# A change to a kernel

A Trainium2 kernel in Tile for eight cores. Each change is traced through the code before it is run; then its result is given, and at the end why.

## The inputs

From the reference program:

~~~python
kernel_name = 'mk_flamingo_gated_d1_seqx_r2_3cc987'
~~~

The reference program's inputs, by name, type and shape, before any split over the cores:

~~~text
x: bfloat16 [8, 512, 1024]
ctx_2048: bfloat16 [8, 512, 1024]
g_xattn: bfloat16 [1]
g_ffn: bfloat16 [1]
L0_xattn_time_decay: bfloat16 [1024]
L0_xattn_time_first: bfloat16 [1024]
L0_ffn_w1: bfloat16 [4096, 1024]
L0_ffn_b1: bfloat16 [4096]
L0_ffn_w2: bfloat16 [1024, 4096]
L0_ffn_b2: bfloat16 [1024]
~~~

## The kernel

This version passes the check below. Parts that the changes do not touch are left out, as marked.

~~~python
import math
from contextlib import ExitStack
from concourse import bass, mybir
from concourse.libnrt import PhysicalAddress, get_dma_mask_from_physical, logical_to_physical_core_id
from concourse.masks import make_identity
F = mybir.dt.float32
FR = mybir.dt.float32r
B = mybir.dt.bfloat16
H = mybir.dt.float16
ACT = mybir.ActivationFunctionType
OP = mybir.AluOpType
AX = mybir.AxisListType.X
ENG = mybir.EngineType
EIGHT = ("core_a", "core_b", "hbm")
GROUPS = [list(range(8))]
MAGIC = 1536.0
# ... lines 17 to 26 left out
def kernel(tc, ins, outs):
    nc = tc.nc
    with nc.allow_low_precision(reason="float32r, fp16 and bf16 intermediates"):
        with tc.manual_schedule(engines={ENG.PE, ENG.DVE, ENG.Activation}):
            _body(tc, nc, ins, outs[0])
def _body(tc, nc, ins, out):
# ... lines 33 to 35 left out
    with ExitStack() as st:
        P = st.enter_context(tc.sbuf_pool(name="persist", bufs=1))
        PB = st.enter_context(tc.sbuf_pool(name="pb", bufs=2))
        PS = st.enter_context(tc.psum_pool(name="ps", bufs=2))
        def bank(shape, dt, name, tag):
            return PS.tile(shape, dt, name=name, tag=tag)
        st1 = ExitStack()
        S1 = st1.enter_context(tc.sbuf_pool(name="s1", bufs=1, side="right"))
# ... lines 44 to 50 stand in the diff
        b2b = P.tile([128, 1024], B, name="b2b")
        for a in (0, 2, 1, 3):
            sy.dma_start(out=x[:, a, :], in_=x_in[a * 128 : (a + 1) * 128, :])
        sy.dma_start(out=gb[:, 0:1], in_=ins["g_xattn"][:].partition_broadcast(128))
        sy.dma_start(out=gb[:, 1:2], in_=ins["g_ffn"][:].partition_broadcast(128))
        sy.dma_start(out=pack[0:32, :], in_=ins["L0_ffn_b1"].rearrange("(a p) -> a p", p=128))
        sy.dma_start(out=pack[32:40, :], in_=ins["L0_xattn_time_decay"].rearrange("(a p) -> a p", p=128))
        sy.dma_start(out=pack[40:48, :], in_=ins["L0_xattn_time_first"].rearrange("(a p) -> a p", p=128))
        sy.dma_start(out=w1[:, 0, :], in_=w1_in[0:128, :])
        sy.dma_start(out=ctx[:], in_=c_in.rearrange("(a p) c -> p a c", p=128))
        sy.dma_start(out=w1[:, 1:4, :], in_=w1_in[128:512, :].rearrange("(a p) c -> p a c", p=128))
        own = (sy.partition_id() // 4) * 2048
        sy.dma_start(out=w2[:, 0:2048], in_=w2_in[:, bass.ds(own, 2048)])
        sy.dma_start(out=w2[:, 2048:4096], in_=w2_in[:, bass.ds(2048 - own, 2048)])
        sy.dma_start(out=b2b[:], in_=ins["L0_ffn_b2"][:].partition_broadcast(128))
        idf = P.tile([128, 128], F, name="idf")
        make_identity(nc, idf[:])
        onf = P.tile([128, 128], F, name="onf")
        g.memset(onf[:], 1.0)
        cst = P.tile([128, 4], F, name="cst")
# ... lines 71 to 78 stand in the diff
        mnb = S1.tile([128, 128], B, name="mnb")
        wrm = S1.tile([128, 512], B, name="wrm")
# ... lines 81 to 86 stand in the diff
        v.memset(wrm[:], 0.0)
        dif = S1.tile([128, 129], B, name="dif")
        g.memset(dif[:], 0.0)
        g.affine_select(out=dif[:], in_=dif[:], compare_op=OP.not_equal, fill=1.0, base=0,
                        pattern=[[-1, 129]], channel_multiplier=1)
        g.affine_select(out=dif[:], in_=dif[:], compare_op=OP.not_equal, fill=-1.0, base=1,
                        pattern=[[-1, 129]], channel_multiplier=1)
        S = S1.tile([128, 8, 513], F, name="S")
        g.memset(S[:, :, 0:1], NEG)
        gg = S1.tile([128, 4, 513], F, name="gg")
        g.memset(gg[:, :, 0:1], 0.0)
        def warm(n, tag, after=False, src=wrm):
            if after:
                v.memset(wrm[:, 0:2], 0.0)
            wp = bank([128, 512], F, "wp", tag)
            for i in range(n):
                pe.matmul(wp[:], idb[:], src[:, 0:512], start=True, stop=True, skip_group_check=True)
        th = P.tile([128, 2], F, name="th")
        ngr = S1.tile([128, 128], FR, name="ngr")
        gih = S1.tile([128, 128], H, name="gih")
        s.preload_act_table_set("sigmoid_and_others")
        prm = P.tile([128, 48], F, name="prm")
        b1c, uc = prm[:, 0:32], prm[:, 40:48]
        wc = P.tile([128, 8], F, name="wc")
        ew = P.tile([128, 8], F, name="ew")
# ... lines 112 to 117 left out
        def bn(a):
# ... lines 119 to 121 left out
            v.tensor_scalar(ve[:, a : a + 1], mv[:, a, 1:2], 0.0, 1e-5, OP.max, OP.add)
        def rstd(a, n):
            s.activation(rs[:, a : a + n], ve[:, a : a + n], ACT.Ln)
            s.activation(rs[:, a : a + n], rs[:, a : a + n], ACT.Exp, scale=-0.5)
        def nmean(eng, a, n=1):
            eng.scalar_tensor_tensor(nm[:, a : a + n], mv[:, a : a + n, 0], -1.0, rs[:, a : a + n], OP.mult, OP.mult)
        s.activation(xn[:, 2], x[:, 2], ACT.Identity, accum_out=stats[:, 2, 0, 0:1])
        s.activation(xn[:, 2], x[:, 2], ACT.Square, accum_out=stats[:, 2, 0, 1:2])
        bn(0)
        g.tensor_tensor(rs[:, 0:1], ve[:, 0:1], cst[:, 1:2], OP.pow)
        g.tensor_scalar(nm[:, 0:1], mv[:, 0, 0:1], rs[:, 0:1], -1.0, OP.mult, OP.mult)
        g.tensor_scalar(xn[:, 0], x[:, 0], rs[:, 0:1], nm[:, 0:1], OP.mult, OP.add)
# ... lines 134 to 141 left out
        v.scalar_tensor_tensor(mv[:, 2, 1:2], stats[:, 2, 0, 1:2], 1.0 / 1024, stats[:, 2, 0, 2:3], OP.mult, OP.subtract)
        v.bn_aggr(mv[:, 3, :], stats[:, 3].rearrange("p j c -> p (j c)"))
        g.tensor_scalar(nm[:, 1:2], mv[:, 1, 0:1], rs[:, 1:2], -1.0, OP.mult, OP.mult)
        g.tensor_scalar(xn[:, 1], x[:, 1], rs[:, 1:2], nm[:, 1:2], OP.mult, OP.add)
        v.tensor_scalar(ve[:, 2:4], mv[:, 2:4, 1], 0.0, 1e-5, OP.max, OP.add)
        rstd(2, 2)
        pk = bank([128, 48], B, "pk", "st")
        pe.transpose(pk[:], pack[:], idb[0:48, 0:48])
        v.tensor_copy(prm[:], pk[:])
        nmean(v, 2)
        s.activation(xn[:, 2, 0:640], x[:, 2, 0:640], ACT.Identity, bias=nm[:, 2:3], scale=rs[:, 2:3])
        v.tensor_scalar(xn[:, 3], x[:, 3], mv[:, 3, 0:1], rs[:, 3:4], OP.subtract, OP.mult)
        v.tensor_scalar(xn[:, 2, 640:1024], x[:, 2, 640:1024], mv[:, 2, 0:1], rs[:, 2:3], OP.subtract, OP.mult)
        s.activation(wc[:], prm[:, 32:40], ACT.Exp)
# ... lines 156 to 163 stand in the diff
            v.tensor_reduce(sw[:, a, 0:1], w1[:, a, :], AX, OP.max, apply_absolute_value=True)
            v.tensor_scalar(sw[:, a, 0:1], sw[:, a, 0:1], 1.0 / QMAX, 1e-8, OP.mult, OP.max)
            v.reciprocal(sw[:, a, 1:2], sw[:, a, 0:1])
            wq[a] = q = PB.tile([128, 1024], H, name="q")
# ... lines 168 to 190 stand in the diff
                s.activation(wt[:], wq.pop(a)[:], ACT.Identity, bias=cst[:, 2:3])
# ... lines 192 to 203 stand in the diff
                          start=(a == 0), stop=(a == 3 and not more), skip_group_check=True)
        nkm = S1.tile([128, 8], F, name="nkm")
        nbs = S1.tile([128, 8], F, name="nbs")
        bg = S1.tile([128, 8], F, name="bg")
        eks, kps = {}, {}
        def kmat(c):
            kps[c] = kp = bank([128, 512], F, "kp", ("k", "k", "st")[c % 3])
# ... lines 211 to 213 left out
        def km(c):
            kp = kps.pop(c)
            v.tensor_reduce(nkm[:, c : c + 1], kp[:], AX, OP.max, negate=True)
            ek = R1.tile([128, 512], F, name="ek", bufs=4)
            s.activation(ek[:], kp[:], ACT.Exp, bias=nkm[:, c : c + 1])
            s.copy(kview(c).bitcast(F), kp[:].rearrange("p (a f) -> p a f", a=4))
            eks[c] = ek
        def sscan(c):
            v.tensor_tensor_scan(S[:, c, 1:513], ew[:, c : c + 1].to_broadcast([128, 512]), eks.pop(c)[:], 0.0,
                                 OP.mult, OP.add)
        def ln(c):
            s.activation(S[:, c, 1:513], S[:, c, 1:513], ACT.Ln, scale=float(2.0**28))
        sss, dvs, xps, dps, pps, sqs, stat, es = {}, {}, {}, {}, {}, {}, {}, {}
        x1 = P.tile([128, 8, 512], FR, name="x1")
        def dpm(c):
            g.tensor_tensor(kview(c).bitcast(F), kview(c).bitcast(F),
                            S[:, c, 0:512].rearrange("p (a f) -> p a f", a=4), OP.subtract)
        def gates(c):
            dp = kview(c).bitcast(F)
            gc = gg[:, c % 4, 1:513].rearrange("p (a f) -> p a f", a=4)
            s.activation(gc, dp, ACT.Sigmoid, bias=bg[:, c : c + 1], scale=-1.0)
            sss[c] = R1.tile([128, 512], F, name="ss", bufs=4)
            s.activation(sss[c][:].rearrange("p (a f) -> p a f", a=4), dp, ACT.Sigmoid, bias=nbs[:, c : c + 1], scale=-1.0)
        def dvm(c):
            dvs[c] = dv = bank([128, 512], F, "dv", "dv")
            for a in range(4):
                n = 129 if a < 3 else 128
                pe.matmul(dv[:, a * 128 : a * 128 + n], ctx[:, a, c * 128 : (c + 1) * 128], dif[:, 0:n],
                          start=(a == 0), stop=(a == 3), skip_group_check=True)
        def xpm(c):
            xps[c] = xp = bank([128, 512], F, "xp", ("xp", "xp", "k", "k")[c % 4])
            n = 0
            for a in range(4):
                for lhs, rhs in ((x, idb), (ctx, gih)):
                    pe.matmul(xp[:, a * 128 : (a + 1) * 128], lhs[:, a, c * 128 : (c + 1) * 128], rhs[:],
                              start=(n == 0), stop=False, skip_group_check=True)
                    n += 1
        def escan(c):
            es[c] = e = R1.tile([128, 512], F, name="e", bufs=3)
            v.tensor_tensor_scan(e[:], gg[:, c % 4, 0:512], dvs.pop(c)[:], 0.0, OP.mult, OP.add)
        def ppm(c):
            pps[c] = pp = R1.tile([128, 512], FR, name="pp")
            eng = g if c in POOL_PP else v
            eng.tensor_tensor(pp[:], es.pop(c)[:], sss.pop(c)[:], OP.mult)
        def xfm(c):
            pe.matmul(xps[c][:], ngr[:], pps.pop(c)[:], start=False, stop=True, skip_group_check=True)
        def x1c(c):
            xp = xps.pop(c)
            sqs[c] = sq = R1.tile([128, 512], B, name="sq", bufs=4)
            s.copy(x1[:, c], xp[:])
            if c in (4, 5, 7):
                s.activation(sq[:], xp[:], ACT.Square)
# ... lines 266 to 269 left out
        def stats2(c):
            if c == 0:
                stat[0] = bank([128, 512], F, "sm", "st")
                stat[1] = bank([128, 512], F, "sq_ps", "st")
            pe.matmul(stat[0][:], mnr[:], x1[:, c], start=(c == 0), stop=(c == 7), skip_group_check=True)
            pe.matmul(stat[1][:], mnb[:], sqs.pop(c)[:], start=(c == 0), stop=(c == 7), skip_group_check=True)
        POOL_PP = (2, 5)
        v.tensor_scalar(gih[:], idf[:], th[:, 0:1], None, OP.mult)
        v.tensor_scalar(ngr[:], idf[:], th[:, 0:1], -1.0, OP.mult, OP.mult)
# ... lines 279 to 281 left out
        for c in range(8):
# ... lines 283 to 295 left out
            if c == 6:
                warm(3, "st", True)
        warm(3, "st", True)
        sscan(7)
        ln(7)
        v.scalar_tensor_tensor(nbs[:], uc, C28, nkm[:], OP.add, OP.add)
        v.scalar_tensor_tensor(bg[:], wc[:], C28, nkm[:], OP.add, OP.add)
        v.tensor_scalar(nbs[:], nbs[:], -1.0, None, OP.mult)
        v.tensor_scalar(bg[:], bg[:], -1.0, None, OP.mult)
        warm(8, "st", True)
        w1_scale(0)
        s.preload_act_table_set("sigmoid_and_others")
        dpm(7)
        for i in range(9):
            if i < 8:
                gates(i)
            if 3 <= i < 8:
                x1c(i - 3)
            if i < 8:
                escan(i)
            if 1 <= i < 7:
                dvm(i + 1)
# ... lines 318 to 323 stand in the diff
            if i == 1:
                q_clamp(0)
            if i >= 6:
                stats2(i - 4)
        ZT = ("xp", "xp", "dv", "dv", "k", "st", "k", "st")
        zs = {}
        def z_a(c):
# ... lines 331 to 345 stand in the diff
        nmr = S1.tile([1, 512], FR, name="nmr")
        s.activation(m2[:], stat[0][:], ACT.Square)
        s.preload_act_table_set("natural_log_exp_and_others")
# ... lines 349 to 355 stand in the diff
        def absz(c):
            if c == 3 or c >= 5:
                z_a(c)
            pe.matmul(zs[c][:], onr[0:1, :], nmr[:], start=False, stop=True, skip_group_check=True)
            azs[c] = az = R1.tile([128, 512], F, name="az", tag="ek", bufs=4)
            s.activation(az[:], zs[c][:], ACT.Abs)
        s.activation(rst[:], rst[:], ACT.Ln)
        s.activation(rst[:], rst[:], ACT.Exp, scale=-0.5)
        absz(0)
        absz(1)
        for c in range(8):
            if c >= 2:
                absz(c)
            az = azs.pop(c)
            v.tensor_tensor_reduce(az[:], az[:], rst[:], 1.0, 0.0, OP.mult, OP.max, am[:, c : c + 1])
        z0 = R1.tile([128, 512], F, name="z0", tag="e", bufs=3)
        s.copy(z0[:], zs[4][:])
        zc = {4: z0}
        for c in (7, 6, 5):
# ... lines 375 to 380 stand in the diff
            bp = bank([128, 128], F, "bp", tag)
# ... lines 382 to 388 stand in the diff
            v.tensor_reduce(sc[:, 0:1], al[:].rearrange("p r f -> p (r f)"), AX, OP.max)
            v.tensor_scalar(sc[:, 0:1], sc[:, 0:1], 1.0 / QMAX, 1e-8, OP.mult, OP.max)
            v.reciprocal(sc[:, 1:2], sc[:, 0:1])
            return sc
        def xhm(c):
# ... lines 394 to 408 stand in the diff
                s.activation(t, xh[:, c : c + n], ACT.Identity, bias=cst[:, 0:1], scale=sx[:, 1:2])
            else:
                eng.tensor_scalar(t, xh[:, c : c + n], sx[:, 1:2], MAGIC, OP.mult, OP.add)
            return t, c, n
        def xq_b(t, c, n):
# ... lines 414 to 467 stand in the diff
        WX = S2.tile([128, 2, 8, 8, 128], B, name="WX")
        xb = [S2.tile([128, 1024], B, name=f"xb{a}") for a in range(3)]
        def w2_part(a):
            v.tensor_reduce(sw2[:, a : a + 1], w2[:, a * 1024 : (a + 1) * 1024], AX, OP.max, apply_absolute_value=True)
        def w2_scale():
            v.tensor_reduce(sw2[:, 4:5], sw2[:, 0:4], AX, OP.max)
            v.tensor_scalar(sw2[:, 4:5], sw2[:, 4:5], 1.0 / QMAX, 1e-8, OP.mult, OP.max)
            v.reciprocal(sw2[:, 5:6], sw2[:, 4:5])
        rows = {}
        def w2_dg():
            rows[0] = dg = P.tile([128, 128], F, name="dg", tag="dg")
            v.tensor_scalar(dg[:], idf[:], sw2[:, 4:5], None, OP.mult)
        def w2_row(tag):
            rows[1] = bp = bank([128, 128], F, "bp", tag)
            pe.matmul(bp[:], onf[:], rows[0][:], start=True, stop=True)
# ... lines 483 to 492 stand in the diff
            if a < 2:
                wt, dst = q_evac(4 + a, a == 0), WD[:, a]
# ... lines 495 to 501 stand in the diff
        def xbt(n, tag):
            a, j = n // 2, n % 2
            if len(xb) == a:
                xb.append(PB.tile([128, 1024], B, name=f"xb{a}", tag="q"))
            xt[n] = tp = bank([128, 4, 128], FR, "tpx", tag)
            for c in range(4):
                pe.transpose(tp[:, c], x1[:, j * 4 + c, a * 128 : (a + 1) * 128], idr[:])
        def xbc(n, dve=False):
            a, j = n // 2, n % 2
            dst, src = xb[a][:, j * 512 : (j + 1) * 512], xt.pop(n)[:].bitcast(F).rearrange("p c f -> p (c f)")
            if dve:
# ... lines 513 to 644 stand in the diff
        EE = P.tile([128, 4, 4, 128], F, name="EE", tag="w2")
        E = [EE[:, n] for n in range(4)]
        X1 = P.tile([128, 2, 4, 8, 128], B, name="X1", tag="x1")
        pieces = [(0, 512, 512), (1, 512, 512), (2, 0, 512), (3, 0, 512)]
        pieces += [(a, c, 256) for a in (2, 3) for c in (512, 768)] + [(a, c, 256) for a in (0, 1) for c in (0, 256)]
        own_out, evs = {}, {}
        def ev_tile(pool, tag, ns):
            e = pool.tile([128, 8 * sum(pieces[n][2] for n in ns)], B, name="ev", tag=tag)
# ... lines 653 to 666 left out
        h16 = {}
        def qa(eng, a, t, k, r0=0, n=4):
            src = HT[a][:, k * 4 + r0 : k * 4 + r0 + n, t * 256 : (t + 1) * 256]
            h16[a, t, k, r0] = d = R2.tile([128, 4, 256], H, name="h16", bufs=3)[:, 0:n]
            if eng is s:
                s.activation(d, src, ACT.Identity, bias=cst[:, 0:1], scale=sh[:, 1:2])
            else:
                v.tensor_scalar(d, src, sh[:, 1:2], MAGIC, OP.mult, OP.add)
        def qb(a, t, k, r0=0, n=4):
            d = h16[a, t, k, r0]
            v.tensor_scalar(d, d, MAGIC - QMAX, MAGIC + QMAX, OP.max, OP.min)
        def qc(a, t, k, r0=0, n=4):
            v.tensor_scalar(A(a, t, k)[:, r0 : r0 + n], h16.pop((a, t, k, r0)), MAGIC, None, OP.subtract)
        KK = [(a, rr) for a in range(4) for rr in range(4)]
        def step(ps, lhs, rhs, j, a, rr, start, stop, cols=slice(0, 4)):
            it = rr * 4 + a
            pe.matmul(ps[:], lhs(a)[:, rr, j * 128 : (j + 1) * 128], rhs(it // 8)[:, cols, it % 8, :],
                      start=start, stop=stop, skip_group_check=True)
        def product(pss, lhs, rhs, start=True, stop=True, js=(0, 1), cols=slice(0, 4), inter=False):
            seq = [(j, kk) for kk in KK for j in js] if inter else [(j, kk) for j in js for kk in KK]
            for j, (a, rr) in seq:
                step(pss[j], lhs, rhs, j, a, rr, start and (a, rr) == (0, 0), stop and (a, rr) == (3, 3), cols)
        def r4(ps):
            return ps[:].rearrange("p (r f) -> p r f", f=128)
        def fin(n, ps, add=None):
            a, h0, w = pieces[n]
            nb, b0 = w // 128, h0 // 128
            fr = frow[:, b0 : b0 + nb, :]
            tmp = PB.tile([128, 4, 128], F, name="tmp", tag="wt")[:, 0:nb]
            o = own_out[n].rearrange("p (r f) -> p r f", f=128)
            xr = xb[a][:, h0 : h0 + w].rearrange("p (r f) -> p r f", f=128)
            if add is not None:
                v.tensor_tensor(tmp, r4(ps), add, OP.add)
                v.tensor_tensor(tmp, tmp, fr, OP.mult)
            else:
                v.tensor_tensor(tmp, r4(ps), fr, OP.mult)
            v.tensor_tensor(o, tmp, xr, OP.add)
        def to_root(cc, sems, ns, first):
            for arm in tc.SwitchCoreId([ENG.Pool, ENG.SP], n=256):
                me = arm.logical % 8
                top = logical_to_physical_core_id(arm.logical - me, arm.node_id_4, trn_type="TRN2")
                if me:
                    pa = PhysicalAddress.from_phys(top, node_id=arm.node_id_4)
                    mask = get_dma_mask_from_physical(int(arm) % 128, top)
                    for n, sem in zip(ns, sems):
                        cc.remote_dma(evs[n][:, me - 1, :], own_out[n], remote_sem=sem,
                                      pid=pa.pnc, routing_id=pa.rid, dma_engine_mask=mask)
                else:
                    if first:
                        cc.wait_entry_barrier(synchronizes=[evs[ns[0]]])
# ... lines 717 to 719 left out
                    for n, sem in zip(ns, sems):
                        a, h0, w = pieces[n]
                        rows = slice(a * 128, (a + 1) * 128)
                        sy.dma_start(out=out[0, rows, h0 : h0 + w], in_=own_out[n])
                        cc.wait_inc(sem, total, acquire=[evs[n]])
                        sy.dma_start(out=out[1:8, rows, h0 : h0 + w].rearrange("r p c -> p r c"), in_=evs[n])
        def pair(tag):
            return [bank([128, 512], F, "mm", tag) for j in range(2)]
        v.memset(X1[:, :, :, 0, 0:1], 0.0)
        for n in range(8):
            g.tensor_tensor(X1[:, n // 4, n % 4], WD[:, n // 4, n % 4], WD[:, n // 4, 4 + n % 4], OP.add)
# ... lines 731 to 740 left out
        frow2 = frow[:].rearrange("p r f -> p (r f)")
# ... lines 742 to 746 left out
        product(c3, lambda a: A(a, 0, 0), lambda c: WX[:, c, 4:8], stop=False, inter=True)
# ... lines 748 to 752 left out
        for j in range(2):
            s.copy(E[j], r4(c3[j]))
        c4 = pair("dv")
        product(c4, lambda a: A(a, 1, 1), lambda c: WX[:, c, 0:4], stop=False)
        for n in range(8):
            c, q = n // 4, n % 4
            g.tensor_tensor(WX[:, c, 4 + q], WX[:, c, 4 + q], X1[:, c, q], OP.add)
        for a in range(4):
            v.tensor_tensor(xb[a][:], xb[a][:], b2b[:], OP.add)
# ... lines 762 to 764 left out
            v.tensor_tensor(Y5(a), A(a, 0, 0), A(a, 0, 1), OP.add)
        for j in range(2):
            v.tensor_tensor(E[j], E[j], r4(c4[j]), OP.add)
        product(c3, Y5, lambda c: WD[:, c, 4:8], start=False)
        for a in range(4):
# ... lines 770 to 772 left out
            v.tensor_tensor(Y2(a), A(a, 1, 0), A(a, 1, 1), OP.add)
        for a in range(4):
            v.tensor_tensor(Y1(a), A(a, 0, 0), A(a, 1, 1), OP.add)
        product(c4, Y2, lambda c: WD[:, c, 0:4], start=False)
        ev_tile(P, "W1_3", (0, 1))
        for j in range(2):
            fin(j, c3[j])
            v.tensor_tensor(E[2 + j], E[j], r4(c3[j]), OP.subtract)
        with tc.collective(replica_groups=GROUPS, shared_outs=[evs[0], evs[1]], sems=3) as cc:
            passed = cc.remote_sem_update_broadcast(cc.sems[2]).ins
            to_root(cc, cc.sems[:2], range(2), False)
            cc.wait_inc(cc.sems[2], passed.remote_sem_inc(), acquire=[evs[0]])
        for n in range(4):
            g.tensor_tensor(WX[:, 0, n], WX[:, 0, n], X1[:, 0, n], OP.add)
        for a in range(4):
            v.tensor_tensor(A(a, 1, 0), A(a, 1, 0), A(a, 0, 0), OP.subtract)
        for a in range(4):
            v.tensor_tensor(A(a, 0, 1), A(a, 0, 1), A(a, 1, 1), OP.subtract)
        c1 = [bank([128, 256], F, "mm", tag) for tag in ("xp", "xp", "st", "st")]
        for n in range(4):
            product({n // 2: c1[n]}, Y1, lambda c: X1[:, c], stop=False, js=(n // 2,),
                    cols=slice(n % 2 * 2, n % 2 * 2 + 2))
        ev_tile(S2, "WD", range(2, 8))
        ev_tile(P, "W1_3", range(8, 12))
        def add1(n):
            e = E[2 + n // 2][:, n % 2 * 2 : n % 2 * 2 + 2]
            v.tensor_tensor(e, e, r4(c1[n]), OP.add)
# ... lines 800 to 802 left out
        v.tensor_tensor(E[0], E[0], r4(c4[0]), OP.subtract)
        fin(3, c4[1])
        v.tensor_tensor(E[1], E[1], r4(c4[1]), OP.subtract)
        for n in range(2):
            v.tensor_tensor(WX[:, 1, n], WX[:, 1, n], X1[:, 1, n], OP.add)
        add1(2)
        for n in range(2, 4):
            v.tensor_tensor(WX[:, 1, n], WX[:, 1, n], X1[:, 1, n], OP.add)
        add1(3)
        def scaled(n, a, c):
            v.tensor_tensor(E[n], E[n], frow[:, c : c + 4, :], OP.mult)
# ... lines 814 to 819 left out
        with tc.collective(replica_groups=GROUPS, shared_outs=[evs[n] for n in range(2, 12)], sems=10) as cc:
            to_root(cc, cc.sems[0:2], (2, 3), True)
            scaled(0, 2, 4)
            scaled(1, 3, 4)
            for n in range(4, 8):
                j, b0 = (n - 4) // 2, n % 2 * 2
                product({j: c1[n - 4]}, lambda a: A(a, 1, 0), lambda c: WX[:, c, 4:8], start=False, js=(j,),
                        cols=slice(b0, b0 + 2))
# ... lines 828 to 830 left out
                to_root(cc, cc.sems[n - 2 : n - 1], (n,), False)
            for n in range(8, 12):
                j, b0 = (n - 8) // 2, n % 2 * 2
                ps = bank([128, 256], F, "mm", "k" if n < 10 else "dv")
                product({j: ps}, lambda a: A(a, 0, 1), lambda c: WX[:, c, 0:4], js=(j,), cols=slice(b0, b0 + 2))
                half(n, b0, r4(ps), E[2 + j])
                to_root(cc, cc.sems[n - 2 : n - 1], (n,), False)
~~~

## The check

Each version is built for the chip and then run in the instruction-level simulator with its race detector on. The run must end, and the outputs must be finite and agree with the reference within bounds. A version can fail by a data race, a semaphore race, a deadlock, NaN or inf, wrong values, a read of memory that it has not written, or a refusal by the build. The simulator fills memory that was never written with NaN and refuses most reads of bytes that still belong to an earlier tile. Tile gives a tile its slot at its first write; tiles of one tag take their slots in the order in which the code first writes them, while other ready work may be reordered; a deadlock over slots is found when the kernel is built.

## Change 1, to the kernel above

~~~diff
--- before.py
+++ after.py
@@ -44,7 +44,9 @@
         R1 = st1.enter_context(tc.sbuf_pool(name="r1", bufs=2, side="right"))
         x = S1.tile([128, 4, 1024], B, name="x")
         ctx = S1.tile([128, 4, 1024], B, name="ctx")
-        w1 = P.tile([128, 4, 1024], B, name="w1", tag="W1_3")
+        w1x = P.tile([128, 6, 1024], B, name="w1", tag="W1_3")
+        w1 = w1x[:, 0:4]
+        nD = w1x[:, 4:6].rearrange("p a (b f) -> p (a b) f", f=512)
         w2 = P.tile([128, 4096], B, name="w2")
         pack = P.tile([48, 128], B, name="pack")
         gb = P.tile([128, 2], B, name="gb")
@@ -71,8 +73,10 @@
         g.memset(cst[:, 0:1], MAGIC)
         g.memset(cst[:, 1:2], -0.5)
         g.memset(cst[:, 2:3], -MAGIC)
+        g.memset(cst[:, 3:4], 2 * MAGIC)
         idb = P.tile([128, 128], B, name="idb")
         idh = P.tile([128, 128], H, name="idh")
+        idn = P.tile([128, 128], H, name="idn")
         idr = P.tile([128, 128], FR, name="idr")
         onr = S1.tile([128, 128], FR, name="onr")
         mnr = S1.tile([128, 128], FR, name="mnr")
@@ -81,6 +85,7 @@
         v.tensor_copy(idb[:], idf[:])
         v.tensor_copy(idr[:], idf[:])
         v.tensor_copy(idh[:], idf[:])
+        v.tensor_scalar(idn[:], idf[:], -1.0, None, OP.mult)
         v.tensor_copy(onr[:], onf[:])
         v.tensor_scalar(mnr[:], onf[:], 1.0 / 1024, None, OP.mult)
         v.tensor_scalar(mnb[:], onf[:], 1.0 / 1024, None, OP.mult)
@@ -156,8 +161,7 @@
         s.activation(ew[:], wc[:], ACT.Exp, scale=-1.0)
         sw = P.tile([128, 4, 2], F, name="sw")
         W1 = [P.tile([128, 8, 8, 128], B, name=f"W1_{a}") for a in range(2)]
-        T2 = P.tile([128, 9, 8, 128], B, name="W1_2")
-        W1 += [T2[:, 1:9], None]
+        W1 += [P.tile([128, 8, 8, 128], B, name="W1_2"), None]
         sw1a = P.tile([128, 4, 8, 1], F, name="sw1a")
         wq = {}
         def w1_scale(a):
@@ -168,23 +172,49 @@
             g.tensor_scalar(q[:], w1[:, a], sw[:, a, 1:2], MAGIC, OP.mult, OP.add)
         def q_clamp(a):
             v.tensor_scalar(wq[a][:], wq[a][:], MAGIC - QMAX, MAGIC + QMAX, OP.max, OP.min)
-        def w1_sum(a):
+        def w1_tr(a, tags):
             q = wq[a]
-            own, other = (q[:, 0:512], q[:, 512:1024]) if a == 2 else (q[:, 512:1024], q[:, 0:512])
-            v.scalar_tensor_tensor(other, other, MAGIC, own, OP.subtract, OP.add)
+            ps = [bank([128, 4, 128], F, "tp", tag) for tag in tags]
+            for h in range(2):
+                single = h == a % 2
+                for k in range(4):
+                    halves = (h,) if single else (0, 1)
+                    for x in halves:
+                        pe.matmul(ps[h][:, k], q[:, x * 512 + k * 128 : x * 512 + k * 128 + 128],
+                                  idh[:] if single and h == 0 else idn[:],
+                                  start=(k == 0 and x == halves[0]), stop=(k == 3 and x == halves[-1]),
+                                  skip_group_check=True)
+            wq[a] = ps
+        def w1_evac(a, act, wt, h):
+            cols, offs = ((2, 3), (-MAGIC, 2 * MAGIC)) if a % 2 == 0 else ((3, 0), (2 * MAGIC, MAGIC))
+            dst, src = wt[:, 4 * h : 4 * h + 4], wq[a][h][:]
+            if act:
+                s.activation(dst, src, ACT.Identity, bias=cst[:, cols[h] : cols[h] + 1])
+            else:
+                v.tensor_scalar(dst, src, offs[h], None, OP.add)
         def q_tr(a, tag):
             tp = bank([128, 8, 128], H, "tp", tag)
             for k in range(8):
                 pe.transpose(tp[:, k], wq[a][:, k * 128 : (k + 1) * 128], idh[:])
             wq[a] = tp
-        def gather(dst, src, dst2=None, src2=None):
-            outs = [dst] + ([dst2] if dst2 is not None else [])
+        def gather(*parts):
+            outs = [dst for dst, src in parts]
             with tc.collective(replica_groups=GROUPS, shared_outs=outs, sems=1) as cc:
                 i = 0
-                if dst2 is not None:
-                    i += cc.remote_dma_broadcast_einops(dst2, src2, remote_sem=cc.sems[0], repeat="R p f -> S p R f")
-                i += cc.remote_dma_broadcast_einops(dst, src, remote_sem=cc.sems[0], repeat="R p f -> S p R f")
+                for dst, src in parts:
+                    i += cc.remote_dma_broadcast_einops(dst, src, remote_sem=cc.sems[0], repeat="R p f -> S p R f")
                 cc.wait_inc(cc.sems[0], i, acquire=outs)
+        class Gather:
+            def __init__(self, *outs):
+                self.outs, self.inc = list(outs), 0
+                self.block = tc.collective(replica_groups=GROUPS, shared_outs=self.outs, sems=1)
+                self.cc = self.block.__enter__()
+            def send(self, dst, src):
+                self.inc += self.cc.remote_dma_broadcast_einops(dst, src, remote_sem=self.cc.sems[0],
+                                                                repeat="R p f -> S p R f")
+            def done(self):
+                self.cc.wait_inc(self.cc.sems[0], self.inc, acquire=self.outs)
+                self.block.__exit__(None, None, None)
         def q_evac(a, act=False):
             wt = PB.tile([128, 8, 128], B, name="wt")
             if act:
@@ -192,12 +222,10 @@
             else:
                 v.tensor_scalar(wt[:], wq.pop(a)[:], MAGIC, None, OP.subtract)
             return wt
-        def w1_send(a, act=False):
-            wt = q_evac(a, act)
-            if a == 3:
-                W1[3] = P.tile([128, 8, 8, 128], B, name="W1_3", tag="W1_3")
-            gather(W1[a][:].rearrange("p r k f -> p r (k f)"), wt[:].rearrange("p k f -> p (k f)"),
-                   sw1a[:, a], sw[:, a, 0:1])
+        def W1flat(a):
+            return W1[a][:].rearrange("p r k f -> p r (k f)")
+        def w1_parts(a, wt):
+            return (sw1a[:, a], sw[:, a, 0:1]), (W1flat(a), wt[:].rearrange("p k f -> p (k f)"))
         def emit_k(ps, c, more):
             for a in range(4):
                 pe.matmul(ps[:, a * 128 : (a + 1) * 128], xn[:, a, c * 128 : (c + 1) * 128], idr[:],
@@ -318,6 +346,8 @@
                 xpm(i + 1)
             if i in (4, 5):
                 stats2(i - 4)
+            if i == 7:
+                w1_tr(0, ("dv", "dv"))
             if 1 <= i < 9:
                 ppm(i - 1)
                 xfm(i - 1)
@@ -331,15 +361,18 @@
             zs[c] = zp = bank([128, 512], F, "zp", ZT[c])
             pe.matmul(zp[:], idr[:], x1[:, c], start=True, stop=False, skip_group_check=True)
         x1c(5)
+        wt0 = PB.tile([128, 8, 128], B, name="wt")
+        w1_evac(0, False, wt0, 0)
         x1c(6)
         x1c(7)
+        w1_evac(0, False, wt0, 1)
+        gather(*w1_parts(0, wt0))
         w1_scale(1)
         for c in (5, 6, 7):
             stats2(c)
         z_a(0)
         z_a(1)
         z_a(2)
-        q_tr(0, "dv")
         z_a(4)
         rst = S1.tile([128, 512], F, name="rst")
         m2 = R1.tile([128, 512], F, name="m2", tag="e", bufs=3)
@@ -349,7 +382,7 @@
         v.tensor_tensor(rst[:], stat[1][:], m2[:], OP.subtract)
         v.tensor_scalar(rst[:], rst[:], 0.0, 1e-5, OP.max, OP.add)
         v.tensor_scalar(nmr[:], stat[0][0:1, :], -1.0, None, OP.mult)
-        w1_send(0)
+        q_clamp(1)
         am = S1.tile([128, 8], F, name="am")
         xh = S1.tile([128, 8, 512], F, name="xh", tag="S")
         azs = {}
@@ -375,6 +408,7 @@
             zc[c] = R1.tile([128, 512], F, name="zc", tag="ss", bufs=4)
             s.copy(zc[c][:], zs[c][:])
             g.tensor_tensor(xh[:, c], zc[c][:], rst[:], OP.mult)
+        g.tensor_tensor(xh[:, 4], zc[4][:], rst[:], OP.mult)
         def scale_send(cols, name, tag):
             loc = P.tile([128, 1], F, name=name + "l")
             v.tensor_reduce(loc[:], cols, AX, OP.max)
@@ -382,7 +416,7 @@
             pe.matmul(bp[:], loc[:].to_broadcast([128, 128]), idf[:], start=True, stop=True)
             v.tensor_reduce(loc[:], bp[:], AX, OP.max)
             al = P.tile([128, 8, 1], F, name=name + "a")
-            gather(al[:], loc[:])
+            gather((al[:], loc[:]))
             return al
         def scale_recv(al, name):
             sc = P.tile([128, 2], F, name=name + "s")
@@ -394,15 +428,21 @@
             v.tensor_tensor(xh[:, c], zc.get(c, zs[c])[:], rst[:], OP.mult)
         s.preload_act_table_set("gelu_and_others")
         al = scale_send(am[:], "gx", "k")
-        q_clamp(1)
-        warm(7, "k")
-        for c in range(4):
-            xhm(c)
-        q_tr(1, "xp")
+        w1_tr(1, ("st", "st"))
+        warm(6, "k")
+        for c in (3, 2):
+            zc[c] = R1.tile([128, 512], F, name="zc", tag="ek", bufs=4)
+            s.copy(zc[c][:], zs[c][:])
+            g.tensor_tensor(xh[:, c], zc[c][:], rst[:], OP.mult)
+        xhm(0)
+        wt1 = PB.tile([128, 8, 128], B, name="wt")
+        w1_evac(1, False, wt1, 0)
+        w1_evac(1, True, wt1, 1)
+        gather(*w1_parts(1, wt1))
         warm(4, "k")
         sx = scale_recv(al, "gx")
         xq = P.tile([128, 8, 512], B, name="xq")
-        ssc = P.tile([128, 4, 8], F, name="ssc")
+        ssc = P.tile([128, 2, 4, 8], F, name="ssc")
         def xq_a(eng, c, n):
             t = R1.tile([128, 2, 512], H, name="xq16", tag="ss", bufs=4)[:, 0:n]
             if eng is s:
@@ -414,54 +454,36 @@
             v.tensor_scalar(t, t, MAGIC - QMAX, MAGIC + QMAX, OP.max, OP.min)
         def xq_c(t, c, n):
             v.tensor_scalar(xq[:, c : c + n], t, MAGIC, None, OP.subtract)
+        def xq_d(k, t):
+            v.tensor_tensor(nD[:, k], xq[:, k + 4], xq[:, k], OP.subtract)
         a7 = xq_a(v, 7, 1)
         a6 = xq_a(s, 6, 1)
         xq_b(*a7)
         xq_c(*a7)
+        a4 = xq_a(s, 4, 1)
+        xq_b(*a6)
+        xq_c(*a6)
+        a5 = xq_a(s, 5, 1)
+        xhm(1)
+        xq_b(*a4)
+        xq_c(*a4)
         a0 = xq_a(v, 0, 1)
-        a5 = xq_a(s, 5, 1)
-        xq_b(*a0)
-        xq_b(*a6)
-        xq_c(*a0)
-        xq_c(*a6)
         a1 = xq_a(s, 1, 1)
         xq_b(*a5)
-        xhm(4)
         xq_c(*a5)
         a3 = xq_a(s, 3, 1)
-        xq_b(*a1)
-        a2 = xq_a(v, 2, 1)
-        xq_c(*a1)
-        a4 = xq_a(s, 4, 1)
-        xq_b(*a2)
-        xq_b(*a3)
-        xq_c(*a2)
-        xq_c(*a3)
-        xq_b(*a4)
-        xq_c(*a4)
-        w1_send(1)
+        a2 = xq_a(s, 2, 1)
+        for t in (a0, a1, a3, a2):
+            xq_b(*t)
+            xq_c(*t)
+            xq_d(t[1], t)
         st1.close()
         S2 = st.enter_context(tc.sbuf_pool(name="s2", bufs=1, side="right"))
         R2 = st.enter_context(tc.sbuf_pool(name="r2", bufs=2, side="right"))
         HT = [S2.tile([128, 8, 512], F, name="h0")]
         hm = P.tile([128, 33], F, name="hm")
-        order = [(a, r) for a in range(4) for r in range(8)]
+        HT.append(W1[0][:].rearrange("p r k f -> p r (k f)").bitcast(F))
         TAGS = ("k", "dv", "xp", "st")
-        def mm1(group):
-            pss = [bank([128, 512], F, "mm", TAGS[idx % 4]) for idx in group]
-            for n, k in enumerate((7, 0, 6, 5, 1, 2, 3, 4)):
-                for idx, ps in zip(group, pss):
-                    a, r = order[idx]
-                    pe.matmul(ps[:], W1[a][:, r, k, :], xq[:, k, :], start=(n == 0), stop=(n == 7))
-            for idx, ps in zip(group, pss):
-                a, r = order[idx]
-                it = r * 4 + a
-                if r == 0:
-                    v.tensor_scalar(ssc[:, a], sw1a[:, a, :, 0], sx[:, 0:1], None, OP.mult)
-                    if a:
-                        HT.append(P.tile([128, 8, 512], F, name=f"h{a}", tag=f"W1_{a - 1}"))
-                s.activation(HT[a][:, r], ps[:], ACT.Gelu, bias=b1c[:, it : it + 1], scale=ssc[:, a, r : r + 1])
-                v.tensor_reduce(hm[:, idx : idx + 1], HT[a][:, r], AX, OP.max, apply_absolute_value=True)
         sw2 = P.tile([128, 6], F, name="sw2")
         frow = S2.tile([128, 8, 128], F, name="frow")
         WD = S2.tile([128, 2, 8, 8, 128], B, name="WD", tag="WD")
@@ -483,10 +505,10 @@
         def w2_row2():
             row = P.tile([128, 128], F, name="row", tag="dg")
             v.tensor_copy(row[:], rows[1][:])
-            gather(frow[:], row[:])
+            rows[2] = row
         def w2_q(a):
             wq[4 + a] = q = PB.tile([128, 1024], H, name="q")
-            g.tensor_scalar(q[:], w2[:, a * 1024 : (a + 1) * 1024], sw2[:, 5:6], MAGIC, OP.mult, OP.add)
+            s.activation(q[:], w2[:, a * 1024 : (a + 1) * 1024], ACT.Identity, bias=cst[:, 0:1], scale=sw2[:, 5:6])
         def w2_diff(c):
             v.tensor_tensor(wq[6 + c][:], wq[6 + c][:], wq[4 + c][:], OP.subtract)
         def w2_send(a):
@@ -495,7 +517,7 @@
             else:
                 wt, dst = PB.tile([128, 8, 128], B, name="wt"), WX[:, a - 2]
                 s.copy(wt[:], wq.pop(4 + a)[:])
-            gather(dst.rearrange("p r k f -> p r (k f)"), wt[:].rearrange("p k f -> p (k f)"))
+            return dst.rearrange("p r k f -> p r (k f)"), wt[:].rearrange("p k f -> p (k f)")
         def b2s():
             v.tensor_scalar(b2b[:], b2b[:], th[:, 1:2], None, OP.mult)
         xt = {}
@@ -513,132 +535,167 @@
                 v.tensor_copy(dst, src)
             else:
                 s.copy(dst, src)
-        NB11, NB00, Y1x = (R2.tile([128, 4, 256], B, name="yx", tag="h16", bufs=3) for n in range(3))
+        nY1, Y6x, Y7x = (R2.tile([128, 4, 256], B, name="yx", tag="h16", bufs=3) for n in range(3))
         WS = WD[:, 1].rearrange("p r k f -> p (r k f)")
-        Y3x, Y4x, Y6x, Y7x = (WS[:, n * 1024 : (n + 1) * 1024].rearrange("p (k f) -> p k f", k=4) for n in range(4))
-        XS = [[WS[:, 4096 + (3 * b + n) * 512 : 4608 + (3 * b + n) * 512].rearrange("p (k f) -> p k f", k=4)
-               for n in range(3)] for b in range(2)]
+        nDc = WS[:, 0:2048].rearrange("p (k f) -> p k f", k=4)
+        XS = [[WS[:, 2048 + (4 * b + n) * 512 : 2560 + (4 * b + n) * 512].rearrange("p (k f) -> p k f", k=4)
+               for n in range(4)] for b in range(2)]
+        pairs = [((0, n), (1, n)) for n in range(4, 8)] + [((1, n), (1, n + 2)) for n in range(2)]
+        pairs += [((2, n), (3, n)) for n in range(8)]
+        LAST = len(pairs) - 1
         def Bx(k, q):
             return xq[:, 4 * k : 4 * k + 4, q * 256 : (q + 1) * 256]
-        def yx(dst, a, op, b):
-            v.tensor_tensor(dst, a, b, op)
-        nss = P.tile([128, 2, 8], F, name="nss")
-        def pair_scales():
-            for a in (2, 3):
-                v.tensor_scalar(ssc[:, a], sw1a[:, a, :, 0], sx[:, 0:1], None, OP.mult)
-                v.tensor_scalar(nss[:, a - 2], sw1a[:, a, :, 0], sx[:, 0:1], -1.0, OP.mult, OP.mult)
-        side = {
-            3: lambda t: w1_scale(2),
-            4: lambda t: (q_clamp(2), w1_sum(2)),
-            5: lambda t: w1_scale(3),
-            6: lambda t: (q_tr(2, t), q_clamp(3), w1_sum(3)),
-            7: lambda t: (w1_send(2, True), w2_part(0)),
-            8: lambda t: (q_tr(3, t), w2_part(1)),
-            9: lambda t: (w1_send(3, True), w2_part(2)),
-            10: lambda t: (w2_part(3), w2_scale(), w2_q(0), w2_q(2)),
-            11: lambda t: (w2_dg(), b2s(), yx(Y3x, Bx(1, 1), OP.subtract, Bx(0, 1))),
-            12: lambda t: (q_clamp(4), q_clamp(6), w2_diff(0)),
-            13: lambda t: (q_tr(4, t), w2_row("k"), yx(Y4x, Bx(0, 0), OP.subtract, Bx(1, 0)),
-                           yx(Y1x[:], Bx(0, 0), OP.add, Bx(1, 1)),
-                           v.tensor_scalar(NB11[:], Bx(1, 1), -1.0, None, OP.mult)),
-            14: lambda t: (w2_send(0), q_tr(6, t), w2_row2(),
-                           v.tensor_scalar(NB00[:], Bx(0, 0), -1.0, None, OP.mult),
-                           yx(Y7x, Bx(1, 0), OP.add, Bx(1, 1)), yx(Y6x, Bx(0, 0), OP.add, Bx(0, 1)), pair_scales()),
-            15: lambda t: (w2_send(2), w2_q(3), w2_q(1)),
-        }
-        mm1(range(0, 4))
-        side[3](None)
-        for idx in range(4, 16):
-            mm1((idx,))
-            if idx in side:
-                side[idx](TAGS[(idx + 1) % 4])
-        HT.append(P.tile([128, 8, 512], F, name="h2", tag="W1_1"))
-        HT.append(T2[:].rearrange("p r k f -> p r (k f)").bitcast(F)[:, 0:8])
+        def scales(a):
+            v.tensor_scalar(ssc[:, 0, a], sw1a[:, a, :, 0], sx[:, 0:1], None, OP.mult)
+            v.tensor_scalar(ssc[:, 1, a], sw1a[:, a, :, 0], sx[:, 0:1], -1.0, OP.mult, OP.mult)
+        def Ax(a, r, h):
+            return W1[a][:, r, 4 * h : 4 * h + 4]
+        def A00(p):
+            (a, r), _ = pairs[p]
+            return XS[p % 2][3] if a == 1 else Ax(a, r, 0)
+        def nS0(p):
+            (a, r), _ = pairs[p]
+            return Ax(a, r, 0 if a == 1 else 1)
+        ps0 = [bank([128, 512], F, "mm", TAGS[r]) for r in range(4)]
+        for n, k in enumerate((7, 6, 4, 5, 0, 1, 3, 2)):
+            for r in range(4):
+                pe.matmul(ps0[r][:], W1[0][:, r, k, :], (nD if k < 4 else xq)[:, k, :], start=(n == 0), stop=(n == 7))
+        def gelu0(r):
+            s.activation(HT[0][:, r], ps0[r][:], ACT.Gelu, bias=b1c[:, r * 4 : r * 4 + 1], scale=ssc[:, 1, 0, r : r + 1])
         b01, b10 = {}, {}
         def half_mm(ps, lhs, rhs, start, stop):
             for k in range(4):
                 pe.matmul(ps[:], lhs[:, k, :], rhs[:, k, :], start=start and k == 0, stop=stop and k == 3,
                           skip_group_check=True)
-        def hquad(a, p, q):
-            return HT[a][:, p, q * 256 : (q + 1) * 256]
-        def hgelu(a, p, q, src, sc):
-            it = p * 4 + a
-            s.activation(hquad(a, p, q), src, ACT.Gelu, bias=b1c[:, it : it + 1], scale=sc)
-        def pair_x(p):
-            a2, a3, (x1_, x6_, x7_) = W1[2][:, p], W1[3][:, p], XS[p % 2]
-            g.tensor_tensor(x1_, a2[:, 0:4], a3[:, 4:8], OP.add)
-            g.tensor_tensor(x6_, a3[:, 0:4], x1_, OP.subtract)
-            g.tensor_tensor(x7_, a2[:, 4:8], x1_, OP.subtract)
+        def hquad(t, q):
+            return HT[t[0]][:, t[1], q * 256 : (q + 1) * 256]
+        def hgelu(t, q, src, neg):
+            a, r = t
+            it = r * 4 + a
+            s.activation(hquad(t, q), src, ACT.Gelu, bias=b1c[:, it : it + 1], scale=ssc[:, neg, a, r : r + 1])
+        def pair_x(p, eng=g):
+            (a, r), (b, q) = pairs[p]
+            x1_, x6_, x7_, a00 = XS[p % 2]
+            if a == 1:
+                v.tensor_tensor(a00, Ax(a, r, 1), Ax(a, r, 0), OP.subtract)
+            eng.tensor_tensor(x1_, Ax(b, q, 1), A00(p), OP.subtract)
+            eng.tensor_tensor(x6_, x1_, Ax(b, q, 0), OP.subtract)
+            eng.tensor_tensor(x7_, x1_, nS0(p), OP.subtract)
         def pair_a(p):
+            t0, t1 = pairs[p]
             b01[p] = bank([128, 256], F, "mm", "k")
             b10[p] = bank([128, 256], F, "mm", "dv")
             b11 = bank([128, 256], F, "mm", "xp")
-            half_mm(b01[p], W1[2][:, p, 0:4], Y3x, True, False)
-            half_mm(b10[p], W1[3][:, p, 4:8], Y4x, True, False)
-            half_mm(b11, XS[p % 2][0], Y1x, True, True)
-            e = hquad(2, p, 0)
+            d = nD if p < 2 else nDc
+            half_mm(b01[p], A00(p), d[:, :, 256:512], True, False)
+            half_mm(b10[p], Ax(*t1, 1), d[:, :, 0:256], True, False)
+            half_mm(b11, XS[p % 2][0], nY1, True, True)
+            e = hquad(t0, 0)
             s.copy(e, b01[p][:])
             v.tensor_tensor(e, e, b10[p][:], OP.add)
             v.tensor_tensor(e, b11[:], e, OP.subtract)
         def pair_b(p):
-            half_mm(b01[p], W1[2][:, p, 4:8], NB11, False, False)
-            half_mm(b10[p], W1[3][:, p, 0:4], NB00, False, False)
-            hgelu(2, p, 1, b01[p][:], nss[:, 0, p : p + 1])
-            hgelu(3, p, 0, b10[p][:], nss[:, 1, p : p + 1])
+            t0, t1 = pairs[p]
+            half_mm(b01[p], nS0(p), Bx(1, 1), False, False)
+            half_mm(b10[p], Ax(*t1, 0), Bx(0, 0), False, False)
+            hgelu(t0, 1, b01[p][:], 1)
+            hgelu(t1, 0, b10[p][:], 1)
         def pair_c(p):
+            t0, t1 = pairs[p]
             half_mm(b10[p], XS[p % 2][1], Y6x, False, True)
             half_mm(b01[p], XS[p % 2][2], Y7x, False, True)
-            e = hquad(2, p, 0)
-            v.tensor_tensor(hquad(3, p, 1), e, b10.pop(p)[:], OP.add)
+            e = hquad(t0, 0)
+            v.tensor_tensor(hquad(t1, 1), e, b10.pop(p)[:], OP.add)
             v.tensor_tensor(e, e, b01.pop(p)[:], OP.add)
         def pair_gelu(p):
-            hgelu(3, p, 1, hquad(3, p, 1), ssc[:, 3, p : p + 1])
-            hgelu(2, p, 0, hquad(2, p, 0), ssc[:, 2, p : p + 1])
+            t0, t1 = pairs[p]
+            hgelu(t1, 1, hquad(t1, 1), 0)
+            hgelu(t0, 0, hquad(t0, 0), 0)
         def hmax(col, src):
             v.tensor_reduce(hm[:, col : col + 1], src, AX, OP.max, apply_absolute_value=True)
         def pair_max(p):
-            hmax(17 + 2 * p, HT[3][:, p])
-            hmax(16 + 2 * p, HT[2][:, p])
+            (a, r), (b, q) = pairs[p]
+            hmax(5 + 2 * p, HT[b][:, q])
+            hmax(4 + 2 * p, HT[a][:, r])
+        G = {}
+        def w1_first():
+            W1[3] = P.tile([128, 8, 8, 128], B, name="W1_3", tag="W1_3")
+            G[0] = Gather(sw1a[:, 2], W1flat(2), sw1a[:, 3], W1flat(3))
+        def w1_more(a):
+            wt = PB.tile([128, 8, 128], B, name="wt")
+            for h in range(2):
+                w1_evac(a, True, wt, h)
+            for part in w1_parts(a, wt):
+                G[0].send(*part)
+        def w2_first():
+            G[1] = Gather(frow[:], *(x[:, n].rearrange("p r k f -> p r (k f)") for x, n in ((WD, 0), (WX, 0), (WX, 1))))
         pside = {
-            0: lambda: (q_clamp(7), q_clamp(5)),
-            1: lambda: w2_diff(1),
-            2: lambda: q_tr(7, "st"),
-            3: lambda: w2_send(3),
+            0: lambda: (w1_tr(2, ("st", "st")), q_clamp(3), w1_first(), w1_more(2)),
+            1: lambda: (w1_tr(3, ("st", "st")), w1_more(3), w2_part(0)),
+            2: lambda: w2_part(1),
+            3: lambda: (w2_part(2), G[0].done()),
+            4: lambda: (w2_part(3), scales(2), scales(3), w2_scale(), w2_dg()),
+            5: lambda: (w2_row("st"), w2_q(0), w2_q(2), q_clamp(4)),
+            6: lambda: (w2_row2(), q_clamp(6), w2_diff(0), q_tr(4, "st"), w2_first(), G[1].send(*w2_send(0))),
+            7: lambda: (q_tr(6, "st"), G[1].send(frow[:], rows[2][:]), G[1].send(*w2_send(2))),
+            8: lambda: (w2_q(3), b2s()),
+            9: lambda: (w2_q(1), q_clamp(7)),
+            10: lambda: (q_clamp(5), w2_diff(1), q_tr(7, "st")),
+            11: lambda: G[1].send(*w2_send(3)),
+            LAST: lambda: G[1].done(),
         }
-        pair_x(0)
+        scales(0)
+        s.copy(nDc, nD)
+        w1_scale(2)
+        v.scalar_tensor_tensor(nY1[:], Bx(0, 0), -1.0, Bx(1, 1), OP.mult, OP.subtract)
+        w1_scale(3)
+        v.tensor_tensor(Y6x[:], Bx(0, 0), Bx(0, 1), OP.add)
+        v.tensor_tensor(Y7x[:], Bx(1, 0), Bx(1, 1), OP.add)
+        scales(1)
+        q_clamp(2)
+        pair_x(0, v)
         pair_x(1)
+        gelu0(0)
+        gelu0(1)
         pair_a(0)
+        gelu0(2)
+        gelu0(3)
         pair_b(0)
-        for p in range(8):
-            if p + 1 < 8:
+        for n in range(4):
+            hmax(n, HT[0][:, n])
+        for p in range(LAST + 1):
+            if p < LAST:
+                if p == 5:
+                    HT.append(P.tile([128, 8, 512], F, name="h2", tag="W1_1"))
+                    HT.append(W1[2][:].rearrange("p r k f -> p r (k f)").bitcast(F))
                 pair_a(p + 1)
             else:
-                hmax(30, hquad(2, 7, 1))
+                hmax(30, hquad(pairs[p][0], 1))
                 for n in range(4):
                     xbt(n, TAGS[(1 + n) % 4])
             if p:
                 pair_gelu(p - 1)
             pair_c(p)
-            if p + 2 < 8:
+            if p + 2 <= LAST:
                 pair_x(p + 2)
-            if p + 1 < 8:
+            if p < LAST:
                 pair_b(p + 1)
             if p:
                 pair_max(p - 1)
             if p in pside:
                 pside[p]()
-        pair_gelu(7)
+        pair_gelu(LAST)
         for n in range(4):
             xbc(n)
         hmax(31, HT[3][:, 7])
-        hmax(32, hquad(2, 7, 0))
+        hmax(32, HT[2][:, 7, 0:256])
         warm(3, "st", src=b2b)
         al2 = scale_send(hm[:], "gh", "k")
         for n in range(4, 8):
             xbt(n, TAGS[(1 + n) % 4])
             xbc(n, n == 7)
         q_tr(5, "st")
-        w2_send(1)
+        gather(w2_send(1))
         warm(4, "st", src=b2b)
         sh = scale_recv(al2, "gh")
         V = [HT[a][:].bitcast(B).rearrange("p r (t f) -> p r t f", t=2) for a in range(4)]
~~~

### Trace

1. Hunks in order.
 - `w1x` [128,6,1024] bf16 on tag "W1_3"; `w1` is rows 0:4, `nD` rows 4:6 as [128,4,512].
 - `cst[:,3]` becomes 2·MAGIC; `idn` is a negated fp16 identity.
 - `T2` gives way to a plain W1_2 tile.
 - `w1_tr`/`w1_evac` replace `w1_sum`/`q_tr` for w1, two fp32 banks per block. `gather` takes pairs; `Gather` stays open over code.
 - `w1_tr(0)` moves to i == 7, tag dv; send 0 moves earlier.
 - xh rows 4, 3, 2 go to Pool; block 1 uses tag st.
 - `ssc` becomes [128,2,4,8]; xq order changes; `xq_d` writes `nD`.
 - `mm1` is replaced by `ps0` (4 rows) plus 14 pairs; HT[1] aliases W1[0], HT[3] aliases W1[2], h2 takes tag W1_1.
 - w2 quantisation goes to ScalarE; sends sit in G[0] and G[1].

2. Do the signs in `w1_tr` agree with `w1_evac`? a=0: h=0 is single, `idh`, giving M+A0, and offset -M leaves A0. h=1 sums both halves through `idn`: -(2M+A0+A1), and +2M leaves -S. a=1: h=0 gives -S. h=1 is single, x=1, `idn`: -(M+A1), and +M leaves -A1. The ScalarE columns (2,3) hold -M, 2M and (3,0) hold 2M, M. Even blocks hold [A0, -S] and odd blocks [-S, -A1]. fp16 operands pair with fp16 identities, output is fp32.

3. Bits in those banks: start is set only at k=0 on the first half. By the Trainium skill's PSUM page, that clears the whole bank, and later matmuls overwrite where the bit is clear and add where it is set. For k=1, x=0 overwrites and x=1 adds on the same columns. Each bank is 4·128·4 = 2048 bytes, exactly one.

4. `ps0`: k<4 uses A0·(B1-B0), k≥4 uses -S·B1. The sum is A0B1 - A0B0 - A0B1 - A1B1 = -(A0B0+A1B1). `gelu0` uses `ssc[:, 1, 0, ...]`, the negative scale, which restores the sign. The four groups lie in four tags' banks.

5. Pair algebra, p=0, rows (0,4),(1,4). b01 = A00(B11-B01) - S0·B11 = -C01; b10 = -A11(B10-B00) - S1·B00 = -C10; both go to gelu with neg=1. x1 = -A11-A00 with nY1 = -B00-B11 gives the old positive product. x6 = x1+S1 and x7 = x1+S0 equal the old x6 and x7, so `pair_c` is unchanged. For p=4, rows (1,0),(1,2), both blocks are [-S,-A1]: a00 = -A1+S = A0, and `nS0` picks half 0 = -S. Middle p=6 and last p=13 have the even/odd form of p=0.

6. Does HT[1] over W1[0] destroy live weights? One row is 8·128·2 = 2048 bytes, as is 512 fp32, so row n covers row n. For p=0, `hgelu(t1, 0, ...)` writes k 0..3 of W1[0] row 4, i.e. A00. Its readers are `pair_x(0)`, `pair_a(0)`; both precede. The second half (`nS0`) is last read in `pair_b` and first written in `pair_c`. Pairs 4 and 5 write rows 0..3, whose readers are the `ps0` matmuls. HT[3] over W1[2] at p=6..13 follows the same order; pair p touches only its own row.

7. Is h2 given W1[1]'s slot while W1[1] is read? First write is `pair_a(6)` in trip p=5. Last W1[1] reads are `pair_x(5)` at p=3 and `pair_b(5)` at p=4. The matmuls of `pair_c(5)` read XS and Y only. At append time HT has two entries, so h2 is HT[2] and W1[2] is HT[3].

8. Is W1_3 taken from `nD` too early? `w1_first` runs at the end of p=0. `d = nD if p < 2 else nDc`: `pair_a(0)` is before the loop, `pair_a(1)` opens p=0, `pair_a(2)` uses `nDc`. `w1_scale(3)` and the copy to `nDc` are earlier. No later line reads w1x. The tag is 16 KiB through W1[3]; w1x needs 12 KiB.

9. WS bytes: nDc is 0:2048, XS ends at 2048+7·512+512 = 6144 of 8192 elements. `pair_x(p+2)` follows `pair_c(p)`, the last reader of that parity. G[1] names WD half 0 only; half 1 is gathered by `gather(w2_send(1))` after the last pair.

10. PSUM slots, two per tag. dv at i=7: `escan(7)` precedes `w1_tr(0)`, so both are free; z_a(2) follows both evacuations. st for `w1_tr(1)`: zs[5], zs[7] have been copied. k: `b01[1]` needs ps0[0], read by `gelu0(0)`. xp: `b11` of pair 0 takes the slot freed by `xhm(0)`/`xhm(1)`; pair 1 takes ps0[2] after `gelu0(2)`. At p=0 and 1, `w1_tr` on st follows `gelu0(3)` and each other's evacuation. The `xbt` calls at p=13 use slots freed by `pair_c(12)` and `w2_send(3)`.

11. PB tag q: w1_scale(2) needs q0, read by `w1_tr(0)`; w1_scale(3) needs q1, read by `w1_tr(1)`; w2_q(0), w2_q(2) at p=5 need q2, q3, consumed at p=0, 1; w2_q(3) needs wq4, read by `w2_diff(0)` and `q_tr(4)` at p=6; w2_q(1) needs wq6, consumed at p=7. xb3 needs wq7, consumed at p=10. No cycle appears. Tag "ss": a0, a1, a3, a2 reuse the slots of a7, a6, a4, a5, each with its `xq_c` issued earlier.

12. Unwritten reads? `xq_d` for k=0,1,3,2 needs rows 4,5,7,6, all done. `hm`: 0..3, then 4+2p and 5+2p for p≤12 reach 29, then 30, 31, 32: all 33 written. `scales(2)`, `scales(3)` at p=4 and `pair_x(6)` at p=4 follow `G[0].done()` at p=3. `rows[2]` is filled at p=6 and sent at p=7.

13. Do the open blocks deadlock? G[0] spans p=0..3 and G[1] p=6..13; no other gather lies inside either. Each core's sends precede its own wait in dependency order. wt's third use, in `w2_send(3)`, needs only the source read of send 0, which no later wait gates. The four sends of G[0] add into `self.inc`, matched by one wait.

14. Operand legality: Pool receives only SBUF operands (`zc`, `rst`, `W1`, XS). The ScalarE `w2_q` uses [128,1] scale and bias; `xq_a` has that same form. Space: T2 shrinks by 2 KiB, idn adds 256 B, the rest is near zero.

15. Weighing: no fault follows from the printed lines. The riskiest access is HT[1]/HT[3] written over weights of the same row, closed by `half_mm(b01[p], nS0(p), Bx(1, 1), False, False)` standing before `pair_c`. The remaining doubt is the builder's handling of the long-open collectives and lines left out. The forecast is a pass.

Verdict before the run: it passes the check (chance of passing: 77 in 100).

### Result

The version passed the check.

## Why change 1 passed

A near version failed with a data race:

~~~text
concourse.bass_interp.WorkerRaceCondition: Worker process crashed during simulation: 1 (exit code 1), 2 (exit code 1), 3 (exit code 1), 4 (exit code 1), 5 (exit code 1), 6 (exit code 1), 7 (exit code 1), 8 (exit code 1)
Worker 1 raised bass_rust.RaceCondition: Multi-core race on W1_3_951: prior op issued by core 0, current op issued by core 0 (detected on core 0)
READ(W1_3_951) without proper synchronization with prior op WRITE(W1_3_951) that updates collective_3_88 to 12, but this READ only waited on collective_3_88 >= 0.
[cut]
~~~

From that version to this one (the hunks that bear on the fault; 12 others are left out):

~~~diff
--- before.py
+++ after.py
@@ -630,6 +634,6 @@
             1: lambda: (w1_tr(3, ("st", "st")), w1_more(3), w2_part(0)),
             2: lambda: w2_part(1),
-            3: lambda: w2_part(2),
-            4: lambda: (w2_part(3), G[0].done(), scales(2), scales(3), w2_scale(), w2_dg()),
+            3: lambda: (w2_part(2), G[0].done()),
+            4: lambda: (w2_part(3), scales(2), scales(3), w2_scale(), w2_dg()),
             5: lambda: (w2_row("st"), w2_q(0), w2_q(2), q_clamp(4)),
             6: lambda: (w2_row2(), q_clamp(6), w2_diff(0), q_tr(4, "st"), w2_first(), G[1].send(*w2_send(0))),
~~~

The fragile place is the first read of the gathered third and fourth weight blocks. `pairs[6]` is `((2, 0), (3, 0))`, and trip p=4 calls `pair_x(p + 2)` before `pside[4]`. `pair_x(6)` opens with `Ax(b, q, 1)`, which is `W1[3]`.

The deciding rule is a settled fact about the tools. As called here, `cc.wait_inc` executes nothing; of this core's accesses of the `acquire` buffers, it makes only the later ones wait for the count. So `G[0].done()` must stand in the code before the first reader. Here `3: lambda: (w2_part(2), G[0].done())` does so, one trip before `pair_x(6)`, and `acquire=self.outs` holds both W1 blocks and both `sw1a` columns.

The near version had `G[0].done()` in `pside[4]`, after `pair_x(6)` of the same trip. Its message fits: a READ of W1_3 "only waited on collective_3_88 >= 0" against a write that takes that semaphore to 12. The message does not name the reader; `pair_x(6)` is the likely one, since `pair_a(6)` and `scales(3)` come after the declaration in both versions.

Weight overwrites stay safe because each pair writes a row only after its readers; the passing simulator run is consistent with this.

The trace in hindsight. The forecast was right. Step 12 decided it: "`pair_x(6)` at p=4 follow `G[0].done()` at p=3" is the ordering the near version lacked. Step 15 put the risk elsewhere, in the HT aliases.

Step 10 is false in two details: "The `xbt` calls at p=13 use slots freed by `pair_c(12)` and `w2_send(3)`". The xp bank was `b11` of pair 12, freed by the subtract `v.tensor_tensor(e, b11[:], e, OP.subtract)` in `pair_a(12)`. With two slots on st, `xbt(2)` follows `q_tr(6, "st")` and `q_tr(7, "st")`, so the slot it needs is that of `q_tr(6)`, freed by the copy in `w2_send(2)` at p=7 rather than by `w2_send(3)`.

The pass settles step 15's doubt about the long-open collectives for this check. Chip behaviour was not run.

To carry over. When a collective's completion is declared by a late call in a software-pipelined loop, find the earliest prefetching reader of its output, here `pair_x(p + 2)` two trips ahead, and check that the declaration stands before it in code order.
